# A change to a kernel

A Trainium2 kernel in raw Bass for eight cores. Each change is traced through the code before it is run; then its result is given, and at the end why.

## The inputs

The reference program's inputs, by name, type and shape, before any split over the cores:

~~~text
dense_ctx: float32 [512, 16]
ids: int32 [512, 64]
tbl_0: float32 [12500, 16]
tbl_1: float32 [1000, 16]
tbl_2: float32 [1000, 16]
tbl_3: float32 [125000, 16]
tbl_4: float32 [12500, 16]
tbl_5: float32 [1250, 16]
tbl_6: float32 [12500, 16]
tbl_7: float32 [125000, 16]
tbl_8: float32 [1000, 16]
tbl_9: float32 [1250, 16]
tbl_10: float32 [125000, 16]
tbl_11: float32 [12500, 16]
tbl_12: float32 [1250, 16]
tbl_13: float32 [125000, 16]
tbl_14: float32 [1250, 16]
tbl_15: float32 [1000, 16]
tbl_16: float32 [1250, 16]
tbl_17: float32 [1250, 16]
tbl_18: float32 [12500, 16]
tbl_19: float32 [1000, 16]
tbl_20: float32 [12500, 16]
tbl_21: float32 [12500, 16]
tbl_22: float32 [12500, 16]
tbl_23: float32 [125000, 16]
tbl_24: float32 [1250, 16]
tbl_25: float32 [12500, 16]
tbl_26: float32 [125000, 16]
tbl_27: float32 [1000, 16]
tbl_28: float32 [1250, 16]
tbl_29: float32 [1000, 16]
tbl_30: float32 [125000, 16]
tbl_31: float32 [1250, 16]
tbl_32: float32 [125000, 16]
tbl_33: float32 [12500, 16]
tbl_34: float32 [125000, 16]
tbl_35: float32 [1000, 16]
tbl_36: float32 [1250, 16]
tbl_37: float32 [1000, 16]
tbl_38: float32 [12500, 16]
tbl_39: float32 [12500, 16]
tbl_40: float32 [1250, 16]
tbl_41: float32 [125000, 16]
tbl_42: float32 [125000, 16]
tbl_43: float32 [12500, 16]
tbl_44: float32 [1250, 16]
tbl_45: float32 [1000, 16]
tbl_46: float32 [12500, 16]
tbl_47: float32 [125000, 16]
tbl_48: float32 [12500, 16]
tbl_49: float32 [1000, 16]
tbl_50: float32 [125000, 16]
tbl_51: float32 [12500, 16]
tbl_52: float32 [12500, 16]
tbl_53: float32 [1000, 16]
tbl_54: float32 [12500, 16]
tbl_55: float32 [1250, 16]
tbl_56: float32 [1000, 16]
tbl_57: float32 [1000, 16]
tbl_58: float32 [1000, 16]
tbl_59: float32 [1250, 16]
tbl_60: float32 [12500, 16]
tbl_61: float32 [1250, 16]
tbl_62: float32 [1250, 16]
tbl_63: float32 [1000, 16]
W_top1: float32 [400, 512]
b_top1: float32 [512]
W_top2: float32 [512, 256]
b_top2: float32 [256]
W_top3: float32 [256, 1]
L0_rec_W0: float32 [4096, 128]
L0_rec_W1: float32 [8192, 128]
L0_rec_W2: float32 [8192, 128]
~~~

## The kernel

This version passes the check below. Parts that the changes do not touch are left out, as marked.

~~~python
from contextlib import ExitStack
import numpy as np
import concourse.bass as bass
from concourse import mybir
ALU = mybir.AluOpType
ACT = mybir.ActivationFunctionType
AX = mybir.AxisListType
F32 = mybir.dt.float32
F32R = mybir.dt.float32r
I32 = mybir.dt.int32
CORES = 8
P = 128
B = 512
S = B // CORES
F = 64
D = 16
N = 128
TS = P // D
TILES = S // TS
H1, H2 = 512, 256
BLOCK = 32
FG = F + 1
GROUPS = [[0], [1], [2, 3], [4, 5], [6, 7]]
NG = len(GROUPS)
GROUP_OF = {t: g for g, tiles in enumerate(GROUPS) for t in tiles}
WIDE = max(len(tiles) for tiles in GROUPS) * P
WIDTH = [len(tiles) * P for tiles in GROUPS]
LOOKUPS = [len(tiles) * TS // 2 for tiles in GROUPS]
LOOKUP0 = [sum(LOOKUPS[:g]) for g in range(NG)]
TURN = 4
NT0 = BLOCK // 2 + 1
WARMUP = 7
TURN_LEAD = 2
TURNED = [1, 2, 3, 4, 8, 12, 16]
ZBUFS = 12
POOL_PRODUCTS = [[] for _ in GROUPS]
Z_INDEX = {}
for g in range(NG):
    for n in range(NT0):
        Z_INDEX[g, n] = sum((n in POOL_PRODUCTS[g]) == (m in POOL_PRODUCTS[h]) for h, m in Z_INDEX)
POOL_Z = [sum(len(POOL_PRODUCTS[h]) for h in range(g)) for g in range(NG + 1)]
DVE_Z = [g * NT0 - POOL_Z[g] for g in range(NG + 1)]
QUAD = 4
QUADS = F // QUAD
SLOTS = TILES * QUADS
YBANKS = 5
TMPS = 6
ROLES = [
    "DDFPPDPVPDPVDPDP",
    "FPDPDPDPPDPVDPVD",
    "FDPDPVPDPDPDPDPD",
    "FDPDPVPDPDPDPDPD",
    "FDPDPVPDPDPDPDPD",
    "FDPDPVPDPDPDVDVD",
    "FDPDPVPDPDPDVDVD",
    "FPDPDPVPVDVVDDDD",
]
ROLE = "".join(ROLES)
FIRST_D = [t * QUADS + ROLES[t].index("D") for t in range(TILES)]
ADD_LAG = 3
CHUNKS = 8
CH = F // CHUNKS
AHEAD = 3
WHOLE_QUADS = 11
EARLY = -1
HIGH_AT = [-1, 0, 1, 3, 4, 6, 8, 9]
LOW_AT = [1, 3, 16, 18, 20, 7, 9, 11]
HIGH_ORDER = sorted(range(CHUNKS), key=lambda c: HIGH_AT[c])
LOW_ORDER = sorted(range(CHUNKS), key=lambda c: LOW_AT[c])
HIGH0_AFTER = 0
BASE_AT = [None, 2, 11]
W0_SUM_AT, W0_SUM_SLOT = 10, 6
def spread(g, head, tail):
    first, last = GROUPS[g - 1][0] * QUADS + head, (GROUPS[g - 1][-1] + 1) * QUADS - tail
    return [first + j * (last - first) // (STEPS - 1) for j in range(STEPS)]
L0_LAG = 5
STEPS = NT0 + L0_LAG
HEAD = [None, 4, -3, 5, 0]
TAIL = [None, 5, 5, 5, 5]
STEP_SLOT = [None] + [spread(g, HEAD[g], TAIL[g]) for g in range(1, NG)]
POOL_LEAD = 2
POOL_PRODUCTS_AT = {}
# ... lines 83 to 85 left out
HALVES = 5
HALVES_SLOT = [None] + [GROUPS[g][0] * QUADS - HALVES for g in range(1, NG)]
XT_AT = [None, 3, -2, 5, 0]
XT_SLOT = [None] + [GROUPS[g - 1][0] * QUADS + XT_AT[g] for g in range(1, NG)]
FOLD_FROM = [5] * (TILES - 1) + [3]
H1_SLOT = [10] * (TILES - 1) + [8]
G_SLOT = [15] * (TILES - 1) + [12]
BD_SLOT = [12] * (TILES - 2) + [2, 2]
SH = S // 2
LIN1_BANK = [None, 3, 4, 0]
G_LAST_BANK = [1, 2]
NARROW = SLOTS - 2
L2_AT = 123
L2_SECOND = F // 2
COLS = P // SH
LATE_LOOKUPS = [(2, k) for k in range(LOOKUPS[2])]
LOOKUP_FROM = {3: 6, 4: 32}
LOOKUP_STEP = 2
LOOKUP_SLOT = {}
# ... lines 105 to 107 left out
EARLY_LOOKUPS = [(g, k) for g in range(2) for k in range(LOOKUPS[g])]
def acc_ops():
    ops = [(k, 0, k) for k in range(SLOTS) if ROLE[k] == "D"]
    ops += [(v_slot(k), 1, k) for k in range(SLOTS) if ROLE[k] == "V"]
    return [k for _, _, k in sorted(ops)]
def v_slot(k):
    t = k // QUADS
    return min(k + (ADD_LAG if t < TILES - 1 else 1), (t + 1) * QUADS - 1)
ACC_INDEX = {k: e for e, k in enumerate(acc_ops())}
ACT_QUADS = [k for k in range(SLOTS) if ROLE[k] != "D"]
ACT_INDEX = {k: e for e, k in enumerate(ACT_QUADS)}
SECOND = [t * QUADS + ROLES[t].index("P") for t in range(TILES)]
POOL_QUADS = [k for k in range(SLOTS) if ROLE[k] == "P" and k not in SECOND]
CHAIN = {k: sum(m // QUADS == k // QUADS and m < k for m in POOL_QUADS) % 2 ^ (k // QUADS == TILES - 1) for k in POOL_QUADS}
CHAIN_INDEX = {k: sum(m < k and CHAIN[m] == CHAIN[k] for m in POOL_QUADS) for k in POOL_QUADS}
TMP_QUADS = [k for k in range(SLOTS) if ROLE[k] in "PV" and k not in SECOND]
TMP_INDEX = {k: e for e, k in enumerate(TMP_QUADS)}
CHUNKS_AT = {}
# ... lines 126 to 128 left out
TOP_SLOT, TOP_STEP = 101, 3
def accs_through(slot):
    return sum((v_slot(k) if ROLE[k] == "V" else k) <= slot for k in ACC_INDEX)
def accs_by(t):
    return sum(k < t * QUADS for k in ACC_INDEX)
def adds_by(t, chain):
    return sum(k < t * QUADS and CHAIN[k] == chain for k in POOL_QUADS)
def acts_by(t):
    return sum(k < t * QUADS for k in ACT_QUADS)
def tower(nc, tables, ids, mask, mask2, eye, eye2, eye4, w0a, w0b, w1, w2, dense, wt1, wt1d, bt1, wt2, bt2, wt3, y):
    with ExitStack() as ctx:
        def sb(name, shape, dt=F32):
            return ctx.enter_context(nc.sbuf_tensor(name, shape, dt))
        def psum(name, shape):
            return ctx.enter_context(nc.psum_tensor(name, shape, F32))
        def sem(name):
            return ctx.enter_context(nc.semaphore(name))
# ... lines 146 to 157 left out
        w0 = sb("w0", [P, NT0, N])
# ... lines 159 to 165 left out
        select = sb("select", [P, 2, P])
        xs = sb("xs", [P, TILES, F])
# ... lines 168 to 171 left out
        acc_d = sb("acc_d", [P, 2, QUAD * N])
        acc_p = sb("acc_p", [P, 2, 2, QUAD * N])
# ... lines 174 to 184 left out
        yq = psum("yq", [P, YBANKS, QUAD * N])
# ... lines 186 to 191 left out
        warmup_ready = sem("warmup_ready")
        ones_ready = sem("ones_ready")
        looked_up = [sem(f"looked_up{g}") for g in range(NG)]
        ident_in = sem("ident_in")
        masks_in = sem("masks_in")
        w0_in = [sem("w0_in0"), sem("w0_in1"), sem("w0_in2")]
        w0_sum = [sem("w0_sum0"), sem("w0_sum1"), sem("w0_sum2"), sem("w0_sum3")]
        w1_in = [sem(f"w1_in{c}") for c in range(CHUNKS)]
        w1_hi_ready = sem("w1_hi_ready")
        w1_lo_ready = sem("w1_lo_ready")
        w2_in = sem("w2_in")
        top_in = sem("top_in")
        select_ready = sem("select_ready")
        selected = sem("selected")
# ... lines 206 to 226 left out
        acc_half = sem("acc_half")
        pool_add = [sem("pool_add0"), sem("pool_add1")]
        fold = sem("fold")
# ... lines 230 to 246 left out
        w0b_sb = gbuf[:].rearrange("p i s -> p (i s)")[:, 0:(NT0 - 2) * N].rearrange("p (t n) -> p t n", n=N)
# ... lines 248 to 250 left out
        wt2_sb, wt3_sb, hid1, hid2, h2part = (
            z_flat[:, a:b].rearrange("p (k f) -> p k f", f=f) for a, b, f in
            ((0, 1024, H2), (1024, 1152, P), (1152, 1408, S), (1408, 1536, P), (1536, 1792, N)))
        wt3_sb, hid2 = wt3_sb[:, 0, :], hid2[:, 0, :]
        bt2_sb = z_flat[0:1, 1792:1792 + H2]
        W0_PARTS = [(1, 6), (6, 11), (11, NT0 - 1)]
        W0_SUMS = [(0, 1, 6), (1, 6, 11), (2, 13, NT0 - 1), (2, 11, 13)]
        l0acc, xt, xt0 = l0bank[:, 0:WIDE], l0bank[:, WIDE:], yq[:, YBANKS - 1, 0:F]
        xa_out, xb_out = gx[:, 0:WIDE], small[:, 512 - WIDE:]
        xa_first, xb_first = [gx[:, 0:F], small[:, 0:F]], [yq[:, 1, 0:F], yq[:, 2, 0:F]]
        select_a, select_b = select[:, 0, :], select[:, 1, :]
        g_halves = [gx[:, 0:TS // 2 * FG], small[:, 512 - TS // 2 * FG:]]
        l2_out = [l0bank[:, 0:N], l0bank[:, N:2 * N]]
# ... lines 264 to 274 left out
        TOP_LOADED = 16 * (len(large_loads) + len(small_loads))
        block = ctx.enter_context(nc.Block())
        def raw_cols(g, rows):
            k = LOOKUP0[g]
            return raw[rows, k:k + LOOKUPS[g], :].rearrange("p k d -> p (k d)")
        def base_pieces(g):
            half, buf = WIDTH[g] // 2, g % 2
            pieces = []
            for h in range(2):
                cols, r0 = slice(h * half, (h + 1) * half), h * F
                pieces += [(xa[0:F, buf, cols], raw_cols(g, slice(r0, r0 + F))),
                           (xb[0:F, buf, cols], raw_cols(g, slice(r0, r0 + F))),
                           (xa[F:P, buf, cols], raw_cols(g, slice(r0, r0 + F))),
                           (xb[F:F + BLOCK, buf, cols], raw_cols(g, slice(r0 + BLOCK, r0 + F))),
                           (xb[F + BLOCK:P, buf, cols], raw_cols(g, slice(r0, r0 + BLOCK)))]
            return pieces
        def wait_product(engine, g, n):
            if n in POOL_PRODUCTS[g]:
                engine.wait_ge(z_pool, Z_INDEX[g, n] + 1)
            else:
                engine.wait_ge(z_ready, Z_INDEX[g, n] + 1)
        def make_product(engine, nc_engine, g, n, done):
            a, b = (0, TURN) if n == NT0 - 1 else (n // TURN, n % TURN)
            cols, zi = slice(0, WIDTH[g]), g * NT0 + n
            if n > 0 or g > 0:
                engine.wait_ge(turned, g * len(TURNED) + sum(m <= n for m in TURNED))
            if zi >= ZBUFS:
                engine.wait_ge(z_used, zi - ZBUFS + 1)
            in_a = xa_turned[:, a - 1, cols] if a else xa[:, g % 2, cols]
            in_b = xb_turned[:, b - 1, cols] if b else xb[:, g % 2, cols]
            nc_engine.tensor_tensor(z[:, zi % ZBUFS, cols], in_a, in_b, ALU.mult).then_inc(done, 1)
        def wait_base(engine, g):
            if g == 0:
                engine.wait_ge(base_act, 2)
                engine.wait_ge(base_dve, 2)
            elif g == 1:
                engine.wait_ge(base1_act, 2)
            elif g == 2:
                engine.wait_ge(base2_act, 2)
            else:
                engine.wait_ge(base_in[g], 16 * 10)
        def every_other_pair(ap, odd):
            return ap.rearrange("p (a b m) n -> p a b (m n)", b=2, m=2)[:, :, odd, :]
        def quads(sl):
            return sl.rearrange("p (m n) -> p m n", n=N)
        @block.sync
        def _(sp):
            sp.dma_start(ids_sb[:], ids).then_inc(ids_in, 16)
            for part, (a, b) in enumerate(W0_PARTS):
                if part == 2:
                    sp.wait_ge(lookups_issued, 1)
                first, last = (0 if part == 0 else a), (NT0 if b == NT0 - 1 else b)
                sp.dma_start(w0[:, first:last, :], w0a[:, first:last, :]).then_inc(w0_in[part], 16)
                sp.dma_start(w0b_sb[:, a - 1:b - 1, :], w0b[:, a - 1:b - 1, :]).then_inc(w0_in[part], 16)
                if part == 0:
                    sp.dma_start(ident[:], eye).then_inc(ident_in, 16)
            for c in range(CHUNKS):
                if c >= AHEAD:
                    sp.wait_ge(w1_in[c - AHEAD], 16)
                sp.dma_start(stage[c], w1[:, c * CH:(c + 1) * CH, :]).then_inc(w1_in[c], 16)
                if c == 0:
                    sp.dma_start(half_mask[0:F, :], mask[0:F, 0:TS // 2]).then_inc(masks_in, 16)
                    sp.dma_start(half_mask[F:P, :], mask2[F:P, :]).then_inc(masks_in, 16)
            def bring_base(g):
                sp.wait_ge(looked_up[g], 16 * LOOKUPS[g])
                sp.wait_ge(z_ready, DVE_Z[g - 1])
                if POOL_Z[g - 1] > 0:
                    sp.wait_ge(z_pool, POOL_Z[g - 1])
                sp.wait_ge(xt_ready, g - 1)
                for out, in_ in base_pieces(g):
                    sp.dma_start(out, in_).then_inc(base_in[g], 16)
            sp.wait_ge(y_ready, WHOLE_QUADS)
            sp.wait_ge(w1_hi_ready, CHUNKS)
            sp.wait_ge(w1_lo_ready, len(LOW_ORDER))
            bring_base(3)
            for e in range(2 * CHUNKS):
                if e == W2_LATE:
                    bring_base(4)
                c = e // 2 * CH
                sp.wait_ge(y_ready, W2_SLOT + e * W2_STEP)
                sp.dma_start(every_other_pair(w2_sb[:, c:c + CH, :], e % 2), every_other_pair(w2[:, c:c + CH, :], e % 2)).then_inc(w2_in, 16)
            sp.wait_ge(z_used, NG * NT0)
            for out, in_ in small_loads:
                sp.dma_start(out, in_).then_inc(top_in, 16)
            for e, (out, in_) in enumerate(large_loads):
                sp.wait_ge(y_ready, TOP_SLOT + e * TOP_STEP)
                sp.dma_start(out, in_).then_inc(top_in, 16)
            sp.wait_ge(y_in_sbuf, 1)
            sp.dma_start(y, y_sb[:]).then_inc(y_out, 16)
            sp.wait_ge(y_out, 16)
        @block.gpsimd
        def _(pool):
            def lookup(g, k):
                col = LOOKUP0[g] + k
                nc.gpsimd.indirect_dma_start(out=raw[:, col, :], out_offset=None, in_=tables,
                                             in_offset=bass.IndirectOffsetOnAxis(ap=idx[:, col:col + 1], axis=0)
                                             ).then_inc(looked_up[g], 16)
            def block_diagonal(t):
                g = GROUP_OF[t]
                pool.wait_ge(xs_ready, g + 1)
                pool.wait_ge(xs_hi_ready, g + 1)
                if t == GROUPS[g][0]:
                    tiles = slice(t, t + len(GROUPS[g]))
                    nc.gpsimd.tensor_tensor(xs_lo[:, tiles, :], xs[:, tiles, :], xs_hi[:, tiles, :].bitcast(F32),
                                            ALU.subtract).then_inc(xs_lo_ready, 1)
                if t >= 2:
                    pool.wait_ge(g_ready, 2 * (t - 1))
                pool.wait_ge(xs_lo_ready, g + 1)
                for out, in_ in ((bd_hi, xs_hi), (bd_lo, xs_lo)):
                    nc.gpsimd.tensor_tensor(out[:, t % 2, :, 0:F], in_[:, t:t + 1, :].bitcast(F32).to_broadcast([P, TS // 2, F]),
                                            half_mask[:].unsqueeze(2).to_broadcast([P, TS // 2, F]), ALU.mult).then_inc(bd_ready, 1)
            def add(k):
                t = k // QUADS
                chain = CHAIN[k]
                pool.wait_ge(act_quad, ACT_INDEX[k] + 1)
                if CHAIN_INDEX[k] > 0:
                    pool.wait_ge(pool_add[chain], 16 * CHAIN_INDEX[k])
                nc.gpsimd.dma_start(acc_p[:, t % 2, chain, :], tmp[:, TMP_INDEX[k] % TMPS, :], accum_op=ALU.add
                                    ).then_inc(pool_add[chain], 16)
            pool.wait_ge(ids_in, 16)
            nc.gpsimd.tensor_tensor(idx[:], ids_sb[:, 0:S // 2], ids_sb[:, S // 2:].to_broadcast([P, S // 2]), ALU.add).then_inc(idx_ready, 1)
            pool.wait_ge(idx_ready, 1)
            for n, (g, k) in enumerate(EARLY_LOOKUPS):
                if n == LOOKUPS[0]:
                    nc.gpsimd.memset(y_sb[:], 0.0).then_inc(lookups_issued, 1)
                lookup(g, k)
            pool.wait_ge(z_used, NT0)
            for g, k in LATE_LOOKUPS:
                lookup(g, k)
            pool.wait_ge(masks_in, 16 * 2)
            for out, op in ((bd_hi, ALU.mult), (bd_lo, ALU.subtract)):
                both = half_mask[:].unsqueeze(1).to_broadcast([P, 2, TS // 2])
                nc.gpsimd.tensor_tensor(out[:, :, :, F], both, both, op).then_inc(bd_ready, 1)
            for s in range(SLOTS):
                if s % QUADS == BD_SLOT[s // QUADS]:
                    block_diagonal(s // QUADS)
                for g, n in POOL_PRODUCTS_AT.get(s, ()):
                    if n == POOL_PRODUCTS[g][0]:
                        wait_base(pool, g)
                    make_product(pool, nc.gpsimd, g, n, z_pool)
                for g, k in LOOKUP_SLOT.get(s, ()):
                    lookup(g, k)
                if s in CHAIN:
                    add(s)
            for g in range(NG):
                pool.wait_ge(looked_up[g], 16 * LOOKUPS[g])
        @block.scalar
        def _(act):
            def copy(out, in_, done):
                nc.scalar.activation(out, in_, ACT.Copy).then_inc(done, 1)
            def w1_high(c):
                act.wait_ge(w1_in[c], 16)
                copy(w1_hi[:, c * CH * N:(c + 1) * CH * N], stage[c].rearrange("p i n -> p (i n)"), w1_hi_ready)
            def high(g):
                act.wait_ge(z_used, (g + 1) * NT0)
                if g >= 2:
                    act.wait_ge(y_ready, (GROUPS[g - 2][-1] + 1) * QUADS)
                copy(h0_hi[:, g % 2, 0:WIDTH[g]], l0acc[:, 0:WIDTH[g]], h0_hi_ready)
            def x_out(g):
                act.wait_ge(xt_ready, g + 1)
                n = len(GROUPS[g])
                tiles, x = slice(GROUPS[g][0], GROUPS[g][0] + n), (xt[:, 0:n * F] if g > 0 else xt0).rearrange("p (t i) -> p t i", i=F)
                copy(xs[:, tiles, :], x, xs_ready)
                act.wait_ge(xs_ready, g + 1)
                copy(xs_hi[:, tiles, :], xs[:, tiles, :], xs_hi_ready)
            def scale(k):
                t, q = k // QUADS, k % QUADS
                if ROLE[k] == "F" or k == SECOND[t]:
                    act.wait_ge(xs_ready, GROUP_OF[t] + 1)
                    if t >= 2:
                        act.wait_ge(fold, 4 * (t - 2) + 2)
                    out = acc_p[:, t % 2, 0 if ROLE[k] == "F" else 1, :]
                else:
                    m = TMP_INDEX[k]
                    if m >= TMPS:
                        before = TMP_QUADS[m - TMPS]
                        if ROLE[before] == "P":
                            act.wait_ge(pool_add[CHAIN[before]], 16 * (CHAIN_INDEX[before] + 1))
                        else:
                            act.wait_ge(acc_half, 2 * ACC_INDEX[before] + 2)
                    out = tmp[:, m % TMPS, :]
                act.wait_ge(y_ready, k + 1)
                for m in range(QUAD):
                    i = q * QUAD + m
                    ins = nc.scalar.activation(out[:, m * N:(m + 1) * N], yq[:, k % YBANKS, m * N:(m + 1) * N], ACT.Copy,
                                               scale=xs[:, t, i:i + 1])
                ins.then_inc(act_quad, 1)
            def g_out(t):
                act.wait_ge(g_ready, 2 * (t + 1))
                for half in range(2):
                    s0 = t * TS + half * TS // 2
                    copy(gbuf[:, :, s0:s0 + TS // 2].rearrange("p i s -> p s i"), g_halves[half].rearrange("p (s i) -> p s i", i=FG),
                         g_taken)
            def g_out_last(first, last):
                s0 = (TILES - 1) * TS
                copy(gbuf[:, first:last, s0:s0 + TS // 2].rearrange("p i s -> p s i"),
                     g_last[0].rearrange("p (s i) -> p s i", i=FG)[:, :, first:last], g_taken)
            def h1_high(t):
                act.wait_ge(fold, 4 * t + 4)
                if t >= 2:
                    act.wait_ge(g_ready, 2 * (t - 1))
                copy(h1_hi[:, t % 2, :], h1[:, t % 2, :], h1_hi_ready)
            def rows_out(g, done):
                cols = slice(0, WIDTH[g])
                act.wait_ge(selected, 4 * g + 3)
                copy(xa[:, g % 2, cols], xa_out[:, cols], done)
                act.wait_ge(selected, 4 * g + 4)
                copy(xb[:, g % 2, cols], xb_out[:, cols], done)
            act.wait_ge(ident_in, 16)
# ... lines 484 to 490 left out
            for h in range(2):
                act.wait_ge(selected, 1 + h)
                copy(xa[:, 0, h * F:(h + 1) * F], xa_first[h], base_act)
            x_out(0)
            for e, c in enumerate(HIGH_ORDER):
                if e == HIGH0_AFTER:
                    act.wait_ge(z_used, NT0)
                    copy(h0_whole[:], l0acc[:, 0:P], h0_whole_ready)
                    high(0)
# ... lines 500 to 526 left out
            copy(h2part[:, 0, :], l2_out[0], h2part_ready)
            act.wait_ge(g_ready, 2 * TILES)
            g_out_last(0, L2_SECOND)
            g_out_last(L2_SECOND, FG)
            act.wait_ge(l2_ready, 2)
            copy(h2part[:, 1, :], l2_out[1], h2part_ready)
            act.wait_ge(top_in, TOP_LOADED)
            for m in range(0, H1 // P, 2):
                act.wait_ge(lin1, m + 1)
                nc.scalar.activation(hid1[:, m, :], lin1_out[m], ACT.Relu, bias=bt1_sb[:, m:m + 1]).then_inc(hid1_act, 1)
        @block.vector
        def _(dve):
            def w0_add(e):
                part, a, b = W0_SUMS[e]
                dve.wait_ge(w0_in[part], 32)
                nc.vector.tensor_tensor(w0[:, a:b, :], w0[:, a:b, :], w0b_sb[:, a - 1:b - 1, :], ALU.add).then_inc(w0_sum[e], 1)
            def w1_low(c):
                cols = slice(c * CH * N, (c + 1) * CH * N)
                dve.wait_ge(w1_hi_ready, HIGH_ORDER.index(c) + 1)
                nc.vector.tensor_tensor(w1_lo[:, cols], stage[c].rearrange("p i n -> p (i n)"), w1_hi[:, cols].bitcast(F32),
                                        ALU.subtract).then_inc(w1_lo_ready, 1)
            def turn(g, n):
                cols = slice(0, WIDTH[g])
                if n < TURN:
                    out, in_, by = xb_turned[:, n - 1, cols], xb[:, g % 2, cols], n
                elif n == NT0 - 1:
                    out, in_, by = xb_turned[:, TURN - 1, cols], xb[:, g % 2, cols], n
                else:
                    out, in_, by = xa_turned[:, n // TURN - 1, cols], xa[:, g % 2, cols], -n
                nc.vector.stream_shuffle(out, in_, [(u + by) % BLOCK for u in range(BLOCK)]).then_inc(turned, 1)
            def product(g, n):
                if n == 0:
                    wait_base(dve, g)
                    if g >= 1 and POOL_Z[g] > 0:
                        dve.wait_ge(z_pool, POOL_Z[g])
                    for first in range(1, TURN_LEAD):
                        turn(g, first)
                if n not in POOL_PRODUCTS[g]:
                    make_product(dve, nc.vector, g, n, z_ready)
                if n + TURN_LEAD in TURNED:
                    turn(g, n + TURN_LEAD)
            def low(g):
                cols = slice(0, WIDTH[g])
                dve.wait_ge(h0_hi_ready, g + 1)
                nc.vector.tensor_tensor(h0_lo[:, g % 2, cols], l0acc[:, cols], h0_hi[:, g % 2, cols].bitcast(F32),
                                        ALU.subtract).then_inc(h0_lo_ready, 1)
                first = GROUPS[g][0] * TS
                nc.vector.tensor_reduce(h0sum[:, first:first + WIDTH[g] // D], l0acc[:, cols].rearrange("p (s d) -> p s d", d=D),
                                        AX.X, ALU.add).then_inc(h0_summed, 1)
            def h1_low(t):
                dve.wait_ge(h1_hi_ready, t + 1)
                nc.vector.tensor_tensor(h1_lo[:, t % 2, :], h1[:, t % 2, :], h1_hi[:, t % 2, :].bitcast(F32),
                                        ALU.subtract).then_inc(h1_lo_ready, 1)
            def accumulate(k):
                t, q = k // QUADS, k % QUADS
                e, acc = ACC_INDEX[k], acc_d[:, t % 2, :]
                dve.wait_ge(y_ready, k + 1)
                if k >= NARROW:
                    for m in range(QUAD):
                        i, cols = q * QUAD + m, slice(m % 2 * N, (m % 2 + 1) * N)
                        if m == 0:
                            dve.wait_ge(fold, 4 * t + 3)
                        if m % 2 == 0:
                            dve.wait_ge(acc_half, 2 * e + m // 2)
                        ins = nc.vector.scalar_tensor_tensor(out=acc[:, cols], in0=yq[:, k % YBANKS, m * N:(m + 1) * N],
                                                             scalar=xs[:, t, i:i + 1], in1=acc[:, cols], op0=ALU.mult, op1=ALU.add)
                        if m % 2 == 1:
                            ins.then_inc(acc_half, 1)
                    return
                if NARROW - 2 <= k < NARROW:
                    dve.wait_ge(fold, 4 * t + 3 - (NARROW - k))
                if k == FIRST_D[t]:
                    dve.wait_ge(xs_ready, GROUP_OF[t] + 1)
                    if t >= 2:
                        dve.wait_ge(fold, 4 * (t - 1))
                    nc.vector.tensor_tensor(quads(acc), quads(yq[:, k % YBANKS, :]),
                                            xs[:, t, q * QUAD:(q + 1) * QUAD].unsqueeze(2).to_broadcast([P, QUAD, N]),
                                            ALU.mult).then_inc(acc_half, 2)
                    return
                for m in range(QUAD):
                    i, cols = q * QUAD + m, slice(m * N, (m + 1) * N)
                    if m % 2 == 0:
                        dve.wait_ge(acc_half, 2 * e - 1 + m // 2)
                    ins = nc.vector.scalar_tensor_tensor(out=acc[:, cols], in0=yq[:, k % YBANKS, cols], scalar=xs[:, t, i:i + 1],
                                                         in1=acc[:, cols], op0=ALU.mult, op1=ALU.add)
                    if m % 2 == 1:
                        ins.then_inc(acc_half, 1)
            def add(k):
                e, acc = ACC_INDEX[k], acc_d[:, (k // QUADS) % 2, :]
                dve.wait_ge(act_quad, ACT_INDEX[k] + 1)
                dve.wait_ge(acc_half, 2 * e)
                nc.vector.tensor_tensor(acc, acc, tmp[:, TMP_INDEX[k] % TMPS, :], ALU.add).then_inc(acc_half, 2)
            def fold_step(t, step):
                acc = acc_d[:, t % 2, :]
                if step < 2:
                    if step == 0:
                        dve.wait_ge(acc_half, 2 * accs_by(t + 1))
                        dve.wait_ge(act_quad, acts_by(t + 1))
                    else:
                        dve.wait_ge(fold, 4 * t + 1)
                    dve.wait_ge(pool_add[step], 16 * adds_by(t + 1, step))
                    nc.vector.tensor_tensor(acc, acc, acc_p[:, t % 2, step, :], ALU.add).then_inc(fold, 1)
                elif step == 2:
                    dve.wait_ge(fold, 4 * t + 2)
                    nc.vector.tensor_tensor(acc[:, 0:2 * N], acc[:, 0:2 * N], acc[:, 2 * N:4 * N], ALU.add).then_inc(fold, 1)
                else:
                    dve.wait_ge(fold, 4 * t + 3)
                    if t >= 2:
                        dve.wait_ge(g_ready, 2 * (t - 1))
                    nc.vector.tensor_tensor(h1[:, t % 2, :], acc[:, 0:N], acc[:, N:2 * N], ALU.add).then_inc(fold, 1)
            def fold_last(step):
                t = TILES - 1
                acc = acc_d[:, t % 2, :]
                if step < 2:
                    chain = step
                    dve.wait_ge(acc_half, 2 * accs_through(NARROW - 3 + step))
                    dve.wait_ge(act_quad, ACT_INDEX[SECOND[t]] + 1)
                    dve.wait_ge(pool_add[chain], 16 * adds_by(TILES, chain))
                    if step == 1:
                        dve.wait_ge(fold, 4 * t + 1)
                    nc.vector.tensor_tensor(acc, acc, acc_p[:, t % 2, chain, :], ALU.add).then_inc(fold, 1)
                elif step == 2:
                    dve.wait_ge(fold, 4 * t + 2)
                    dve.wait_ge(acc_half, 2 * accs_through(NARROW - 1))
                    nc.vector.tensor_tensor(acc[:, 0:2 * N], acc[:, 0:2 * N], acc[:, 2 * N:4 * N], ALU.add).then_inc(fold, 1)
                else:
                    dve.wait_ge(acc_half, 2 * accs_by(TILES))
                    dve.wait_ge(g_ready, 2 * (t - 1))
                    nc.vector.tensor_tensor(h1_hi[:, t % 2, :], acc[:, 0:N], acc[:, N:2 * N], ALU.add).then_inc(h1_hi_ready, 1)
                    nc.vector.tensor_tensor(h1[:, t % 2, :], acc[:, 0:N], acc[:, N:2 * N], ALU.add).then_inc(fold, 1)
            nc.vector.memset(acc_d[:, 0, :], 0.0).then_inc(warmup_ready, 1)
            nc.vector.memset(ones[:], 1.0).then_inc(ones_ready, 1)
            w0_add(0)
            w0_add(1)
            for h in range(2):
                dve.wait_ge(selected, 3 + h)
                nc.vector.tensor_copy(xb[:, 0, h * F:(h + 1) * F], xb_first[h]).then_inc(base_dve, 1)
            for n in range(NT0):
                if n == W0_SUM_AT:
                    w0_add(2)
                product(0, n)
            for c in LOW_ORDER:
                if LOW_AT[c] == EARLY:
                    w1_low(c)
            low(0)
            for s in range(SLOTS):
                t, q = s // QUADS, s % QUADS
                for c in LOW_ORDER:
                    if LOW_AT[c] == s:
                        w1_low(c)
                if s == W0_SUM_SLOT:
                    dve.wait_ge(z_used, NT0)
                    w0_add(3)
                if ROLE[s] == "D":
                    accumulate(s)
                for k in range(t * QUADS, s + 1):
                    if ROLE[k] == "V" and v_slot(k) == s:
                        add(k)
                if t >= 1 and 0 <= q - FOLD_FROM[t] < 4:
                    fold_step(t - 1, q - FOLD_FROM[t])
                if NARROW - 3 <= s < NARROW:
                    fold_last(s - NARROW + 3)
                if t >= 1 and q == H1_SLOT[t] + 1:
                    h1_low(t - 1)
                for g in range(1, NG):
                    for j in range(STEPS):
                        if s == STEP_SLOT[g][j] and j < NT0:
                            product(g, j)
                    if s == HALVES_SLOT[g]:
                        low(g)
            fold_last(3)
            dve.wait_ge(fold, 4 * TILES)
            h1_low(TILES - 1)
            dve.wait_ge(g_ready, 2 * TILES)
            s0 = S - TS // 2
            for first, last in ((0, L2_SECOND), (L2_SECOND, FG)):
                nc.vector.tensor_copy(gbuf[:, first:last, s0:S].rearrange("p i s -> p s i"),
                                      g_last[1].rearrange("p (s i) -> p s i", i=FG)[:, :, first:last]).then_inc(g_taken_last, 1)
            dve.wait_ge(h2turned, 1)
            nc.vector.tensor_copy(h2sum[:], h2_out).then_inc(h2sum_ready, 1)
            dve.wait_ge(top_in, TOP_LOADED)
            for m in range(1, H1 // P, 2):
                dve.wait_ge(lin1, m + 1)
                nc.vector.tensor_scalar(hid1[:, m, :], lin1_out[m], bt1_sb[:, m:m + 1], 0.0, ALU.add, ALU.max).then_inc(hid1_dve, 1)
            dve.wait_ge(lin2, 1)
            nc.vector.scalar_tensor_tensor(out=hid2, in0=lin2_out, scalar=0.0, in1=wt3_sb, op0=ALU.max, op1=ALU.mult,
                                           accum_out=y_half[:]).then_inc(y_half_ready, 1)
            dve.wait_ge(lin3, 1)
            nc.vector.tensor_copy(y_sb[:], y_out_bank).then_inc(y_in_sbuf, 1)
        @block.tensor
        def _(pe):
            def select_rows(g):
                pe.wait_ge(looked_up[g], 16 * LOOKUPS[g])
                if g == 0:
                    for outs, select in ((xa_first, select_a), (xb_first, select_b)):
                        for h in range(2):
                            rows = slice(h * F, (h + 1) * F)
                            nc.tensor.matmul(outs[h], select[rows, :], raw_cols(g, rows), start=True, stop=True).then_inc(selected, 1)
                    return
                half = WIDTH[g] // 2
                for h in range(2):
                    rows, cols = slice(h * F, (h + 1) * F), slice(h * half, (h + 1) * half)
                    if h == 1:
                        pe.wait_ge(selected, 4 * g + 2)
                    for out, select in ((xa_out, select_a), (xb_out, select_b)):
                        nc.tensor.matmul(out[:, cols], select[rows, :], raw_cols(g, rows), start=True, stop=True).then_inc(selected, 1)
            def turn_x(g):
                if g == 0:
                    pe.wait_ge(base_act, 2)
                    nc.tensor.transpose(xt0, xa[0:F, 0, 0:P], ident[0:F, 0:F]).then_inc(xt_ready, 1)
                    return
                if g == 1:
                    pe.wait_ge(base1_act, 2)
                elif g == 2:
                    pe.wait_ge(base2_act, 2)
                else:
                    pe.wait_ge(base_in[g], 16 * 10)
                pe.wait_ge(h0_lo_ready, g)
                pe.wait_ge(h0_summed, g)
                for j in range(len(GROUPS[g])):
                    ins = nc.tensor.transpose(xt[:, j * F:(j + 1) * F], xa[0:F, g % 2, j * P:(j + 1) * P], ident[0:F, 0:F])
                ins.then_inc(xt_ready, 1)
            def contract(g, n):
                zi, out = g * NT0 + n, l0acc[:, 0:WIDTH[g]]
                if n == 0 and g > 0:
                    pe.wait_ge(xs_ready, g + 1)
                first, last = n == 0, n == NT0 - 1
                wait_product(pe, g, n)
                moving = z[:, zi % ZBUFS, 0:WIDTH[g]]
                if g == 0 and n in range(*W0_SUMS[3][1:]):
                    nc.tensor.matmul(out, w0[:, n, :], moving, start=first, stop=False)
                    nc.tensor.matmul(out, w0b_sb[:, n - 1, :], moving, start=False, stop=last).then_inc(z_used, 1)
                    return
                if g == 1 and n == W0_SUMS[3][1]:
                    pe.wait_ge(w0_sum[3], 1)
                nc.tensor.matmul(out, w0[:, n, :], moving, start=first, stop=last).then_inc(z_used, 1)
            def bank_free(k):
                if ROLE[k] == "D":
                    pe.wait_ge(acc_half, 2 * ACC_INDEX[k] + 2)
                else:
                    pe.wait_ge(act_quad, ACT_INDEX[k] + 1)
            def l2_free():
                pe.wait_ge(h0_summed, NG)
                pe.wait_ge(xs_ready, NG)
                pe.wait_ge(w2_in, 32 * CHUNKS)
                pe.wait_ge(g_taken, TILES)
            def quad(k):
                t, q = k // QUADS, k % QUADS
                g = GROUP_OF[t]
                if k < WHOLE_QUADS:
                    pe.wait_ge(h0_whole_ready, 1)
                    pe.wait_ge(w1_in[q * QUAD // CH], 16)
                if k == WHOLE_QUADS or q == 0 and g > 0 and t == GROUPS[g][0]:
                    pe.wait_ge(h0_lo_ready, g + 1)
                for c in CHUNKS_AT.get(k, ()):
                    pe.wait_ge(w1_lo_ready, LOW_ORDER.index(c) + 1)
                if k == YBANKS - 1:
                    pe.wait_ge(xs_ready, 1)
# ... lines 785 to 789 left out
                if k < WHOLE_QUADS:
                    c, i = q * QUAD // CH, q * QUAD % CH
                    nc.tensor.matmul(bank, h0_whole[:], stage[c][:, i:i + QUAD, :].rearrange("p i n -> p (i n)"),
                                     start=True, stop=True).then_inc(y_ready, 1)
                    return
                nc.tensor.matmul(bank, h0_hi[:, g % 2, lhs], w1_hi[:, rhs], start=True, stop=False)
                nc.tensor.matmul(bank, h0_hi[:, g % 2, lhs], w1_lo[:, rhs], start=False, stop=False)
                nc.tensor.matmul(bank, h0_lo[:, g % 2, lhs], w1_hi[:, rhs], start=False, stop=True).then_inc(y_ready, 1)
            def layer2(half, i):
                rows = slice(i % COLS * SH, (i % COLS + 1) * SH)
                ins = nc.tensor.matmul(l2_out[half][rows, :], gbuf[:, i, half * SH:(half + 1) * SH], w2_sb[:, i, :],
                                       start=(i < COLS), stop=(i >= F - COLS))
                if i == F - 1:
                    ins.then_inc(l2_ready, 1)
            def h2_turn(half):
                pe.wait_ge(h2part_ready, half + 1)
                ins = nc.tensor.matmul(h2_out[:, half * SH:(half + 1) * SH], h2part[:, half, :], ident4[:], start=True, stop=True)
                if half == 1:
                    ins.then_inc(h2turned, 1)
            def lin1_h1(m):
                nc.tensor.matmul(lin1_out[m], wt1_sb[:, 1, m * P:(m + 1) * P], h1sum, start=False, stop=False)
            def g_product(t):
                pe.wait_ge(h1_hi_ready, t + 1)
                pe.wait_ge(bd_ready, 2 * (t + 2))
                out = g_halves
                if t == TILES - 1:
                    out = g_last
                elif t >= 1:
                    pe.wait_ge(g_taken, 2 * t)
                terms = ((h1_hi, bd_hi), (h1_hi, bd_lo), (h1_lo, bd_hi))
                for e, (left, right) in enumerate(terms):
                    if left is h1_lo:
                        pe.wait_ge(h1_lo_ready, t + 1)
                    for half in range(2):
                        rows = slice(half * P // 2, (half + 1) * P // 2)
                        last = e == len(terms) - 1
                        ins = nc.tensor.matmul(out[half], left[rows, t % 2, :], right[rows, t % 2].rearrange("p s i -> p (s i)"),
                                               start=(e == 0), stop=last)
                        if last:
                            ins.then_inc(g_ready, 1)
            def lin1_h0(m):
                if m == 0:
                    pe.wait_ge(g_taken, 2 * TILES - 2)
                else:
                    bank_free(SLOTS - 1 - (SLOTS - 1 - LIN1_BANK[m]) % YBANKS)
                nc.tensor.matmul(lin1_out[m], wt1_sb[:, 0, m * P:(m + 1) * P], h0sum[:], start=True, stop=False)
            pe.wait_ge(warmup_ready, 1)
            for _ in range(WARMUP):
                nc.tensor.matmul(yq[:, 0, :], acc_d[:, 0, 0:P], acc_d[:, 0, :], start=True, stop=True)
            pe.wait_ge(ident_in, 16)
            pe.wait_ge(select_ready, 10)
            select_rows(0)
            turn_x(0)
            for n in range(NT0):
                for e, (part, a, b) in enumerate(W0_SUMS):
                    if n == (0 if e == 0 else a):
                        if e < 3:
                            pe.wait_ge(w0_sum[e], 1)
                        else:
                            pe.wait_ge(w0_in[part], 32)
                contract(0, n)
            for s in range(SLOTS):
                t, q = s // QUADS, s % QUADS
                quad(s)
                if t >= 1 and q == G_SLOT[t]:
                    g_product(t - 1)
                for g in range(1, NG):
                    if g < len(BASE_AT) and s == BASE_AT[g]:
                        select_rows(g)
                    if s == XT_SLOT[g]:
                        turn_x(g)
                    for j in range(L0_LAG, STEPS):
                        if s == STEP_SLOT[g][j]:
                            contract(g, j - L0_LAG)
                if s == L2_AT:
# ... lines 865 to 873 left out
            pe.wait_ge(ones_ready, 1)
            pe.wait_ge(g_taken, 2 * TILES - 2)
            for half in range(H2 // P):
                nc.tensor.matmul(lin2_out[half * S:(half + 1) * S, :], ones[:], bt2_sb[:, half * P:(half + 1) * P],
# ... lines 878 to 884 left out
            for i in range(F):
                if i % L2_SECOND == 0:
                    pe.wait_ge(g_taken, 2 * TILES - 1 + i // L2_SECOND)
                    pe.wait_ge(g_taken_last, 1 + i // L2_SECOND)
                layer2(1, i)
# ... lines 890 to 895 left out
            for m in all_m:
                nc.tensor.matmul(lin1_out[m], wt1_sb[:, 2, m * P:(m + 1) * P], h2sum[:], start=False, stop=True).then_inc(lin1, 1)
            for n in all_m:
                if n % 2 == 0:
# ... lines 900 to 902 left out
                for half in range(H2 // P):
                    ins = nc.tensor.matmul(lin2_out[half * S:(half + 1) * S, :], hid1[:, n, :], wt2_sb[:, n, half * P:(half + 1) * P],
                                           start=False, stop=(n == H1 // P - 1))
            ins.then_inc(lin2, 1)
            pe.wait_ge(y_half_ready, 1)
            nc.tensor.matmul(y_out_bank, y_half[:], ident2[:], start=True, stop=True).then_inc(lin3, 1)
def kernel(**inputs):
    import concourse.bacc as _bacc
# ... lines 911 to 915 left out
    part, tile = np.arange(P)[:, None], np.arange(NT0)[None, :]
# ... lines 917 to 921 left out
    w0 = a["L0_rec_W0"]
    def by_rows(w, rows):
        return np.ascontiguousarray(w.reshape(-1, rows, w.shape[-1]).transpose(1, 0, 2))
    mask = (np.arange(P)[:, None] // D == np.arange(TS)).astype(np.float32)
# ... lines 926 to 938 left out
    for core in range(CORES):
        rows = slice(core * S, (core + 1) * S)
# ... lines 941 to 948 left out
    args = [nc.dram_tensor(n, x.shape, mybir.dt.from_np(x.dtype), kind="ExternalInput").ap() for n, x in maps[0].items()]
    args.append(nc.dram_tensor("y_dram", (1, S), F32, kind="ExternalOutput").ap())
# ... lines 951 to 954 left out
~~~

## The check

Each version is built for the chip and then run in the instruction-level simulator with its race detector on. The run must end, and the outputs must be finite and agree with the reference within bounds. A version can fail by a data race, a semaphore race, a deadlock, NaN or inf, wrong values, a read of memory that it has not written, or a refusal by the build. The simulator fills memory that was never written with NaN and refuses most reads of bytes that still belong to an earlier tile. The race detector takes semaphore waits and drains, with what follows from them, as order. Queue order serves between TensorE's matmuls and transposes, except in the row-tile case below; on another engine it does not order a compute instruction's write after an earlier compute instruction's read, whatever the distance. It also counts as data races, when nothing orders them, two engines on one PSUM bank and 32-partition quadrant, reads included; two matmuls from different row tiles of one tiling mode into one bank and quadrant; and two Pool instructions in which different Q7 cores both read or both write the same 16 partitions, the cores being counted from each operand's start partition. A wait on an engine's compute instruction covers its earlier compute instructions. Most reads of SBUF or PSUM bytes last written under another tensor's name are refused, padding included.

## Change 1, to the kernel above

~~~diff
--- before.py
+++ after.py
@@ -29,7 +29,8 @@
 LOOKUP0 = [sum(LOOKUPS[:g]) for g in range(NG)]
 TURN = 4
 NT0 = BLOCK // 2 + 1
-WARMUP = 7
+WARMUP = 8
+FILL = 2
 TURN_LEAD = 2
 TURNED = [1, 2, 3, 4, 8, 12, 16]
 ZBUFS = 12
@@ -53,7 +54,7 @@
     "FDPDPVPDPDPDPDPD",
     "FDPDPVPDPDPDVDVD",
     "FDPDPVPDPDPDVDVD",
-    "FPDPDPVPVDVVDDDD",
+    "FPDPDPVPVDVVDVVD",
 ]
 ROLE = "".join(ROLES)
 FIRST_D = [t * QUADS + ROLES[t].index("D") for t in range(TILES)]
@@ -69,7 +70,7 @@
 LOW_ORDER = sorted(range(CHUNKS), key=lambda c: LOW_AT[c])
 HIGH0_AFTER = 0
 BASE_AT = [None, 2, 11]
-W0_SUM_AT, W0_SUM_SLOT = 10, 6
+W0_SUM_SLOT = 6
 def spread(g, head, tail):
     first, last = GROUPS[g - 1][0] * QUADS + head, (GROUPS[g - 1][-1] + 1) * QUADS - tail
     return [first + j * (last - first) // (STEPS - 1) for j in range(STEPS)]
@@ -94,7 +95,7 @@
 SH = S // 2
 LIN1_BANK = [None, 3, 4, 0]
 G_LAST_BANK = [1, 2]
-NARROW = SLOTS - 2
+FOLD_LAST = [SLOTS - 4, SLOTS - 2]
 L2_AT = 123
 L2_SECOND = F // 2
 COLS = P // SH
@@ -195,7 +196,7 @@
         ident_in = sem("ident_in")
         masks_in = sem("masks_in")
         w0_in = [sem("w0_in0"), sem("w0_in1"), sem("w0_in2")]
-        w0_sum = [sem("w0_sum0"), sem("w0_sum1"), sem("w0_sum2"), sem("w0_sum3")]
+        w0_sum = [sem("w0_sum0"), sem("w0_sum1"), sem("w0_sum2")]
         w1_in = [sem(f"w1_in{c}") for c in range(CHUNKS)]
         w1_hi_ready = sem("w1_hi_ready")
         w1_lo_ready = sem("w1_lo_ready")
@@ -254,7 +255,6 @@
         wt3_sb, hid2 = wt3_sb[:, 0, :], hid2[:, 0, :]
         bt2_sb = z_flat[0:1, 1792:1792 + H2]
         W0_PARTS = [(1, 6), (6, 11), (11, NT0 - 1)]
-        W0_SUMS = [(0, 1, 6), (1, 6, 11), (2, 13, NT0 - 1), (2, 11, 13)]
         l0acc, xt, xt0 = l0bank[:, 0:WIDE], l0bank[:, WIDE:], yq[:, YBANKS - 1, 0:F]
         xa_out, xb_out = gx[:, 0:WIDE], small[:, 512 - WIDE:]
         xa_first, xb_first = [gx[:, 0:F], small[:, 0:F]], [yq[:, 1, 0:F], yq[:, 2, 0:F]]
@@ -536,10 +536,10 @@
                 nc.scalar.activation(hid1[:, m, :], lin1_out[m], ACT.Relu, bias=bt1_sb[:, m:m + 1]).then_inc(hid1_act, 1)
         @block.vector
         def _(dve):
-            def w0_add(e):
-                part, a, b = W0_SUMS[e]
+            def w0_add(part):
+                a, b = W0_PARTS[part]
                 dve.wait_ge(w0_in[part], 32)
-                nc.vector.tensor_tensor(w0[:, a:b, :], w0[:, a:b, :], w0b_sb[:, a - 1:b - 1, :], ALU.add).then_inc(w0_sum[e], 1)
+                nc.vector.tensor_tensor(w0[:, a:b, :], w0[:, a:b, :], w0b_sb[:, a - 1:b - 1, :], ALU.add).then_inc(w0_sum[part], 1)
             def w1_low(c):
                 cols = slice(c * CH * N, (c + 1) * CH * N)
                 dve.wait_ge(w1_hi_ready, HIGH_ORDER.index(c) + 1)
@@ -581,20 +581,9 @@
                 t, q = k // QUADS, k % QUADS
                 e, acc = ACC_INDEX[k], acc_d[:, t % 2, :]
                 dve.wait_ge(y_ready, k + 1)
-                if k >= NARROW:
-                    for m in range(QUAD):
-                        i, cols = q * QUAD + m, slice(m % 2 * N, (m % 2 + 1) * N)
-                        if m == 0:
-                            dve.wait_ge(fold, 4 * t + 3)
-                        if m % 2 == 0:
-                            dve.wait_ge(acc_half, 2 * e + m // 2)
-                        ins = nc.vector.scalar_tensor_tensor(out=acc[:, cols], in0=yq[:, k % YBANKS, m * N:(m + 1) * N],
-                                                             scalar=xs[:, t, i:i + 1], in1=acc[:, cols], op0=ALU.mult, op1=ALU.add)
-                        if m % 2 == 1:
-                            ins.then_inc(acc_half, 1)
-                    return
-                if NARROW - 2 <= k < NARROW:
-                    dve.wait_ge(fold, 4 * t + 3 - (NARROW - k))
+                for e_fold, slot in enumerate(FOLD_LAST):
+                    if k > slot:
+                        dve.wait_ge(fold, 4 * t + 1 + e_fold)
                 if k == FIRST_D[t]:
                     dve.wait_ge(xs_ready, GROUP_OF[t] + 1)
                     if t >= 2:
@@ -614,6 +603,9 @@
             def add(k):
                 e, acc = ACC_INDEX[k], acc_d[:, (k // QUADS) % 2, :]
                 dve.wait_ge(act_quad, ACT_INDEX[k] + 1)
+                for e_fold, slot in enumerate(FOLD_LAST):
+                    if v_slot(k) > slot:
+                        dve.wait_ge(fold, 4 * (TILES - 1) + 1 + e_fold)
                 dve.wait_ge(acc_half, 2 * e)
                 nc.vector.tensor_tensor(acc, acc, tmp[:, TMP_INDEX[k] % TMPS, :], ALU.add).then_inc(acc_half, 2)
             def fold_step(t, step):
@@ -638,19 +630,18 @@
                 t = TILES - 1
                 acc = acc_d[:, t % 2, :]
                 if step < 2:
-                    chain = step
-                    dve.wait_ge(acc_half, 2 * accs_through(NARROW - 3 + step))
+                    dve.wait_ge(acc_half, 2 * accs_through(FOLD_LAST[step]))
                     dve.wait_ge(act_quad, ACT_INDEX[SECOND[t]] + 1)
-                    dve.wait_ge(pool_add[chain], 16 * adds_by(TILES, chain))
+                    dve.wait_ge(pool_add[step], 16 * adds_by(TILES, step))
                     if step == 1:
                         dve.wait_ge(fold, 4 * t + 1)
-                    nc.vector.tensor_tensor(acc, acc, acc_p[:, t % 2, chain, :], ALU.add).then_inc(fold, 1)
+                    nc.vector.tensor_tensor(acc, acc, acc_p[:, t % 2, step, :], ALU.add).then_inc(fold, 1)
                 elif step == 2:
                     dve.wait_ge(fold, 4 * t + 2)
-                    dve.wait_ge(acc_half, 2 * accs_through(NARROW - 1))
+                    dve.wait_ge(acc_half, 2 * accs_by(TILES))
                     nc.vector.tensor_tensor(acc[:, 0:2 * N], acc[:, 0:2 * N], acc[:, 2 * N:4 * N], ALU.add).then_inc(fold, 1)
                 else:
-                    dve.wait_ge(acc_half, 2 * accs_by(TILES))
+                    dve.wait_ge(fold, 4 * t + 3)
                     dve.wait_ge(g_ready, 2 * (t - 1))
                     nc.vector.tensor_tensor(h1_hi[:, t % 2, :], acc[:, 0:N], acc[:, N:2 * N], ALU.add).then_inc(h1_hi_ready, 1)
                     nc.vector.tensor_tensor(h1[:, t % 2, :], acc[:, 0:N], acc[:, N:2 * N], ALU.add).then_inc(fold, 1)
@@ -662,8 +653,6 @@
                 dve.wait_ge(selected, 3 + h)
                 nc.vector.tensor_copy(xb[:, 0, h * F:(h + 1) * F], xb_first[h]).then_inc(base_dve, 1)
             for n in range(NT0):
-                if n == W0_SUM_AT:
-                    w0_add(2)
                 product(0, n)
             for c in LOW_ORDER:
                 if LOW_AT[c] == EARLY:
@@ -676,7 +665,7 @@
                         w1_low(c)
                 if s == W0_SUM_SLOT:
                     dve.wait_ge(z_used, NT0)
-                    w0_add(3)
+                    w0_add(2)
                 if ROLE[s] == "D":
                     accumulate(s)
                 for k in range(t * QUADS, s + 1):
@@ -684,8 +673,8 @@
                         add(k)
                 if t >= 1 and 0 <= q - FOLD_FROM[t] < 4:
                     fold_step(t - 1, q - FOLD_FROM[t])
-                if NARROW - 3 <= s < NARROW:
-                    fold_last(s - NARROW + 3)
+                if s in FOLD_LAST:
+                    fold_last(FOLD_LAST.index(s))
                 if t >= 1 and q == H1_SLOT[t] + 1:
                     h1_low(t - 1)
                 for g in range(1, NG):
@@ -694,6 +683,7 @@
                             product(g, j)
                     if s == HALVES_SLOT[g]:
                         low(g)
+            fold_last(2)
             fold_last(3)
             dve.wait_ge(fold, 4 * TILES)
             h1_low(TILES - 1)
@@ -715,21 +705,21 @@
             nc.vector.tensor_copy(y_sb[:], y_out_bank).then_inc(y_in_sbuf, 1)
         @block.tensor
         def _(pe):
-            def select_rows(g):
-                pe.wait_ge(looked_up[g], 16 * LOOKUPS[g])
-                if g == 0:
-                    for outs, select in ((xa_first, select_a), (xb_first, select_b)):
-                        for h in range(2):
-                            rows = slice(h * F, (h + 1) * F)
-                            nc.tensor.matmul(outs[h], select[rows, :], raw_cols(g, rows), start=True, stop=True).then_inc(selected, 1)
-                    return
+            def select_first():
+                pe.wait_ge(looked_up[0], 16 * LOOKUPS[0])
+                for outs, select in ((xa_first, select_a), (xb_first, select_b)):
+                    for h in range(2):
+                        rows = slice(h * F, (h + 1) * F)
+                        nc.tensor.matmul(outs[h], select[rows, :], raw_cols(0, rows), start=True, stop=True).then_inc(selected, 1)
+            def select_rows(g, h):
                 half = WIDTH[g] // 2
-                for h in range(2):
-                    rows, cols = slice(h * F, (h + 1) * F), slice(h * half, (h + 1) * half)
-                    if h == 1:
-                        pe.wait_ge(selected, 4 * g + 2)
-                    for out, select in ((xa_out, select_a), (xb_out, select_b)):
-                        nc.tensor.matmul(out[:, cols], select[rows, :], raw_cols(g, rows), start=True, stop=True).then_inc(selected, 1)
+                rows, cols = slice(h * F, (h + 1) * F), slice(h * half, (h + 1) * half)
+                if h == 0:
+                    pe.wait_ge(looked_up[g], 16 * LOOKUPS[g])
+                else:
+                    pe.wait_ge(selected, 4 * g + 2)
+                for out, select in ((xa_out, select_a), (xb_out, select_b)):
+                    nc.tensor.matmul(out[:, cols], select[rows, :], raw_cols(g, rows), start=True, stop=True).then_inc(selected, 1)
             def turn_x(g):
                 if g == 0:
                     pe.wait_ge(base_act, 2)
@@ -753,12 +743,12 @@
                 first, last = n == 0, n == NT0 - 1
                 wait_product(pe, g, n)
                 moving = z[:, zi % ZBUFS, 0:WIDTH[g]]
-                if g == 0 and n in range(*W0_SUMS[3][1:]):
+                if g == 0 and n in range(*W0_PARTS[2]):
                     nc.tensor.matmul(out, w0[:, n, :], moving, start=first, stop=False)
                     nc.tensor.matmul(out, w0b_sb[:, n - 1, :], moving, start=False, stop=last).then_inc(z_used, 1)
                     return
-                if g == 1 and n == W0_SUMS[3][1]:
-                    pe.wait_ge(w0_sum[3], 1)
+                if g == 1 and n == W0_PARTS[2][0]:
+                    pe.wait_ge(w0_sum[2], 1)
                 nc.tensor.matmul(out, w0[:, n, :], moving, start=first, stop=last).then_inc(z_used, 1)
             def bank_free(k):
                 if ROLE[k] == "D":
@@ -838,15 +828,17 @@
                 nc.tensor.matmul(yq[:, 0, :], acc_d[:, 0, 0:P], acc_d[:, 0, :], start=True, stop=True)
             pe.wait_ge(ident_in, 16)
             pe.wait_ge(select_ready, 10)
-            select_rows(0)
+            select_first()
             turn_x(0)
+            for _ in range(FILL):
+                nc.tensor.matmul(yq[:, 0, 0:P], acc_d[:, 0, 0:P], acc_d[:, 0, 0:P], start=True, stop=True)
             for n in range(NT0):
-                for e, (part, a, b) in enumerate(W0_SUMS):
-                    if n == (0 if e == 0 else a):
-                        if e < 3:
-                            pe.wait_ge(w0_sum[e], 1)
+                for part, (a, b) in enumerate(W0_PARTS):
+                    if n == (0 if part == 0 else a):
+                        if part < 2:
+                            pe.wait_ge(w0_sum[part], 1)
                         else:
-                            pe.wait_ge(w0_in[part], 32)
+                            pe.wait_ge(w0_in[2], 32)
                 contract(0, n)
             for s in range(SLOTS):
                 t, q = s // QUADS, s % QUADS
@@ -854,8 +846,8 @@
                 if t >= 1 and q == G_SLOT[t]:
                     g_product(t - 1)
                 for g in range(1, NG):
-                    if g < len(BASE_AT) and s == BASE_AT[g]:
-                        select_rows(g)
+                    if g < len(BASE_AT) and 0 <= BASE_AT[g] - s < 2:
+                        select_rows(g, 1 - (BASE_AT[g] - s))
                     if s == XT_SLOT[g]:
                         turn_x(g)
                     for j in range(L0_LAG, STEPS):
~~~

### Trace

1. Hunks, in order.
 - `WARMUP` goes from 7 to 8, and `FILL = 2` is new (PSUM `yq` bank 0, reads `acc_d[:, 0]`).
 - Tile 7's role string: slots 125 and 126 turn from D to V (`tmp`, `acc_d[:, 1]`, `act_quad`, `acc_half`).
 - `W0_SUM_AT`, `W0_SUMS` and `w0_sum[3]` go; `w0_add` works by `W0_PARTS`.
 - `NARROW` becomes `FOLD_LAST = [124, 126]`; the narrow branch of `accumulate` goes; `add` and `accumulate` wait on `fold`.
 - `fold_last` gets new counts, and steps 2 and 3 follow the loop.
 - w0 part 2 is summed only at slot 6.
 - `select_rows` splits into `select_first` and `(g, h)` over two slots (`gx`, `small`, `selected`).
 - FILL matmuls come after `turn_x(0)`; `contract` and the w0 wait loop use `W0_PARTS`.

2. FILL. The writer of `acc_d[:, 0, :]` is the DVE memset; PE already passed `pe.wait_ge(warmup_ready, 1)`. Does a later write meet these reads? The first one is `accumulate(0)` (ROLES[0][0] is D, FIRST_D[0]=0), behind `dve.wait_ge(y_ready, 1)`. That increment comes from quad(0), after FILL on PE, so it covers it. Bank 0 is not one of the live banks: `xb_first` is banks 1 and 2, `xt0` is bank 4, `xa_first` is in `gx` and `small`. The matmul has K=128 over all rows, as WARMUP and quad(0) do, so no second row tile enters bank 0. quad(0) writes with `start=True`, so the values left there do not matter.

3. Roles of tile 7, slots 112 to 127: F P D P D P V P V D V V D V V D. With `v_slot` = k+1 capped at 127: 118→119, 120→121, 122→123, 123→124, 125→126, 126→127. `acc_ops` for the tile: 114, 116, 118, 121, 120, 122, 124, 123, 125, 127, 126. With b = `accs_by(7)`, indices run from b to b+10. The DVE loop issues `accumulate(s)` before `add`, which matches this order at 121, 124 and 127.

4. Does the `tmp` ring still hold? TMP_QUADS of tile 7: 115, 117, 118, 119, 120, 122, 123, 125, 126. Slot 125 reuses the buffer of 117 (P): ACT waits on `pool_add` of its chain. Slot 126 reuses that of 118 (V): ACT waits `acc_half` 2·(b+2)+2, reached by DVE at slot 119. Neither wait depends on slot 125 or later. Pool roles are unchanged, so CHAIN and `adds_by` are too: 117 is chain 0, and 115 and 119 are chain 1.

5. Final folds, counting from fold=28 after tile 6 (its four steps run at 115 to 118).
 - s=124: accumulate(124), add(123), then `fold_last(0)`. `accs_through(124)` is b+8, exactly the eight ops issued so far. `act_quad` of 113 also covers the F at 112. fold becomes 29.
 - s=126: add(125) has `v_slot` 126 > 124, so it waits fold 29, then `acc_half` 2(b+8). Then `fold_last(1)` waits 2(b+9) and fold 29; fold becomes 30.
 - s=127: accumulate(127) waits fold 29 and 30, and `acc_half` 2(b+9)-1, then 2(b+9). add(126) waits fold 30 and 2(b+10).
 - After the loop: step 2 waits fold 30 and `2 * accs_by(TILES)` = 2(b+11); fold becomes 31. Step 3 waits fold 31; fold becomes 32, which `dve.wait_ge(fold, 4 * TILES)` meets.
 Every read-after-write on `acc` therefore has its semaphore, which the Trainium skill's VectorE page demands even on one engine. Column slices are back to four distinct quarters per quad, and step 2 folds them after all quads. No term is counted twice.

6. Could a fold wait close a cycle? `fold_last(0)` now needs pool adds 117 and 119 by DVE slot 124 and 126. Pool at 114 waits `g_ready` 12, made by g_product(5) on PE at slot 111. Nothing there depends on DVE 124. PE's g_product(6) at slot 124 needs h1_lo(6), which DVE makes at slot 121. ACT's slot loop is left out, so its placing of g_out(6) is not seen; its inputs come from earlier slots in any case.

7. PSUM banks at the end. `lin1_out[3]` uses bank 0: `bank_free(125)` now takes the V branch, an `act_quad` wait, matching the new ACT reader. Banks 3 and 4 (slots 123, 124) keep their readers. `g_last` uses banks 1 and 2, read by ACT for 126 and by DVE for 127. g_product(7) waits `h1_hi_ready` 8, which follows `fold_last(3)`, hence add(126) and its `act_quad` wait. Both readers are thus ordered before the write.

8. w0 part 2 = (11, 16). contract(0, 11..15) now each run two matmuls, w0a and w0b, with `z_used` incremented once; PE waited `w0_in[2]` 32 at n=11. `stop=last` is false at n=15, and n=16 closes the group with w0[:, 16], loaded in the same part. Does the slot-6 sum overwrite something still read? `dve.wait_ge(z_used, NT0)` stands before it, so group 0's reads are over. Group 1 reads tiles 11 to 15 only after `pe.wait_ge(w0_sum[2], 1)`, at n=11, which is PE slot 9 (j=16: 4+16·7//21). DVE products before slot 6 have j≤5 and need at most `z_used` 11. Hence no cycle, and no doubled term.

9. `w0b_sb` lies in `gbuf`; it is now read for more tiles at slot 6. The first `gbuf` write, g_out(0), waits `g_ready` 2, which follows tile 0's fold on DVE (slot 21 on), after w0_add(2). PE's own reads also precede g_product(0). The bytes and the tensor's name stay the same.

10. Split selection. For g=1, `0 <= 2 - s < 2` gives s=1 with h=0 and s=2 with h=1; for g=2 it gives 10 and 11. Is an earlier start safe in `gx` and `small`? For g=1, `xa_first` was read by ACT, and turn_x(0) waited `base_act` 2. For g=2, turn_x(1) at slot 3 waited `base1_act` 2. The two row tiles write one bank; `pe.wait_ge(selected, 4 * g + 2)` still separates them (6, then 10). ACT's `selected` 4g+3 and 4g+4 still mean both halves of xa, then xb. No g_product uses these banks until slot 31. looked_up[2] needs only `z_used` 17 on Pool, long reached by slot 10.

11. Removed names: no printed line still uses `NARROW`, `W0_SUMS` or `W0_SUM_AT`. The aliases in lines 264 to 274 are left out, and nothing is inferred from them.

12. Weighing: no fault came out of any place. The riskiest new access is ACT's read of bank 1 for slot 126 against g_product(7), closed by `dve.wait_ge(act_quad, ACT_INDEX[k] + 1)` in `add` through to `h1_hi_ready`. Next is the late `w0b_sb` sum, closed by `dve.wait_ge(z_used, NT0)`. The forecast is a pass.

Verdict before the run: it passes the check (chance of passing: 85 in 100).

### Result

The version passed the check. It also gave the right result on a Trainium2 chip.

## Why change 1 passed

A near version failed with a data race:

~~~text
RaceCondition: Single-core race (core 0)
READ(acc_d) without proper synchronization with prior op WRITE(acc_d) which is DVE instruction #378, but this READ is only synchronized with DVE instructions through #377.
Prior Instruction I-1849 : DVE TensorTensor wait:S[pool_add0]>=320 out=[dt.float32@acc_d_set+512:[[1024, 128], [1, 512]]] in=[dt.float32@acc_d_set+512:[[1024, 128], [1, 512]], dt.float32@acc_p_set+1024:[[2048, 128], [1, 512]]] op=AluOpType.add  update:S[fold]++1
[cut]
~~~

From that version to this one:

~~~diff
--- before.py
+++ after.py
@@ -604,4 +604,7 @@
                 e, acc = ACC_INDEX[k], acc_d[:, (k // QUADS) % 2, :]
                 dve.wait_ge(act_quad, ACT_INDEX[k] + 1)
+                for e_fold, slot in enumerate(FOLD_LAST):
+                    if v_slot(k) > slot:
+                        dve.wait_ge(fold, 4 * (TILES - 1) + 1 + e_fold)
                 dve.wait_ge(acc_half, 2 * e)
                 nc.vector.tensor_tensor(acc, acc, tmp[:, TMP_INDEX[k] % TMPS, :], ALU.add).then_inc(acc_half, 2)
~~~

The easiest place to break is the first DVE operation on `acc_d[:, 1, :]` after `fold_last(0)`. That fold runs at slot 124, after `add(123)`. The new roles make slot 125 a V, so the next toucher is `add(125)` at slot 126.

Its old wait, `dve.wait_ge(acc_half, 2 * e)`, has e = b+8 (b = `accs_by(7)`). It therefore reaches only through `add(123)`: `fold_last(0)` increments `fold`, not `acc_half`. The added loop makes `add(125)` wait for fold 29, which closes this.

The near version lacks exactly those three lines. Its message's prior instruction waits `S[pool_add0]>=320`, which is 16 times the 20 chain-0 adds through tile 7, reads `acc_p` at offset 1024 (tile parity 1, chain 0) and increments `fold`: this is `fold_last(0)`. The message calls it #378 and the read ordered only through #377. The reader is not printed; it is likely `add(125)`.

In the kernel before the change, `accumulate(124)` waited fold 29 before `add(123)`, so `add` needed no such wait.

The deciding rule is in the VectorE page: DVE queue order does not make a same-engine read-after-write safe without a semaphore. `add(126)` is also behind `accumulate(127)`, which waits fold 29 and 30.

The trace in hindsight. Step 5 decided it: it gave `add(125)` "waits fold 29, then `acc_half` 2(b+8)", and the near version's race shows what the first of these prevents. One slip, in step 6, does not change the verdict: pool add 119 is on chain 1, so it is `fold_last(1)` at slot 126 that needs it, and `fold_last(0)` needs only 117 of the two. Step 12 called ACT's read of bank 1 the riskiest access, while the demonstrated hazard was the DVE read-after-write that step 5 had closed. Steps 6, 9 and 11 touch left-out lines: ACT's slot loop, where `g_out` is called, and the aliases. The passing run and the right result on the chip settle these for this version.

To carry over. When quads move from a direct accumulate to a deferred add near a fold in place, check that the first operation after the fold waits on the fold's own semaphore, because the accumulator's count does not include the fold.
